# A change to a kernel

A Trainium2 kernel in raw Bass. Each change is traced through the code before it is run; then its result is given, and at the end why.

## The inputs

The reference program's inputs, by name, type and shape:

~~~text
x: float32 [4096, 128]
adj: float32 [4096, 4096]
L0_gnn_t: float32 []
L0_gnn_alpha: float32 []
L0_gnn_beta: float32 []
L1_gnn_kernel: float32 [128, 128]
L1_gnn_bias: float32 [128]
L1_gnn_beta: float32 [4096]
L2_gnn_W: float32 [128, 128]
L2_gnn_b: float32 [128]
L3_gnn_embed: float32 [128, 128]
L3_gnn_layer: float32 [256, 128]
L3_gnn_embed_bias: float32 [128]
L3_gnn_layer_bias: float32 [128]
~~~

## The kernel

This version passes the check below. Parts that the changes do not touch are left out, as marked.

~~~python
from contextlib import ExitStack
import concourse.bass as bass
from concourse import mybir
F32, F16 = mybir.dt.float32, mybir.dt.float16
U8, U16, F8 = mybir.dt.uint8, mybir.dt.uint16, mybir.dt.float8e4
ALU, ACT = mybir.AluOpType, mybir.ActivationFunctionType
N, D = 4096, 128
P = 128
NB = N // P
NP = NB // 2
BC = 4
NCH = NB // BC
CW = BC * P
HALF = N // 2
HPC = 2 * BC
TPH = HALF // 2 // P
NG = 4
GB = NB // NG
RING = 4
Z_AHEAD = 1
EARLY = 2
CAST_AT = [3 * m + r for m in range(HPC) for r in (1, 2)]
TURN_AT = [3 * m + 2 for m in range(HPC)]
PLACE_AT = [3 * m + 8 for m in range(HPC)]
HD_AT = [8 + 3 * m for m in range(NCH)]
H_SCALE = 4096.0
U_SCALE = 16384.0
A_BYTE = 64.0
A_VALUE = 2.0
E_SHIFT = 10.0
LN_EPS, COS_EPS, EPS = 1e-5, 1e-8, 1e-7
MAX_TANH = 1.0 - 1e-6
QUARTERS = ([(0, q) for q in range(7)] + [(1, q) for q in range(7)] + [(0, 7), (1, 7)]
            + [(c, q) for c in range(2, NCH) for q in range(8)])
QUARTERS_3 = ([(c, q) for q4 in ((0, 1, 2, 3), (4, 5), (6, 7)) for c in (0, 1, 2) for q in q4]
              + [(c, q) for c in range(3, NCH) for q in range(8)])
W_01 = [15, 21, 27, 33, 40, 48, 56, 64]
W_AFTER = (W_01, W_01, [15, 21, 29, 36, 47, 52, 63, 68], [19, 21, 28, 34, 41, 49, 57, 64])
T_AFTER = ([w + 5 for w in W_01], (), [20, 26, 37, 43, 54, 59, 70, 75], ())
V_AFTER = tuple([t + 1 for t in ts] for ts in T_AFTER)
def program(nc, x_in, adj, alpha, beta, l1_kernel, l1_bias, l1_beta, l2_w, l2_b, embed, layer,
            embed_bias, layer_bias, out):
    ctx = ExitStack()
    with ctx:
        def sb(name, shape, dt=F32):
            return ctx.enter_context(nc.sbuf_tensor(name, shape, dt))
        def sem(name):
            return ctx.enter_context(nc.semaphore(name))
        ds = bass.ds
        adj_t = sb("adj_t", [P, NP, N], U16)
        adj_u8 = adj_t[:, :, :].bitcast(U8).rearrange("p c (i t) -> p c i t", t=2)
        adj_f8 = adj_t[:, :, :].bitcast(F8).rearrange("p c (i t) -> p c i t", t=2)
        x = sb("x", [P, NB, D])
        LO, HI = 0, 1
        h_a = sb("h_a", [P, NB, 2, D + 2], F16)
        stage = sb("stage", [P, 2, HALF])
        h_c = stage[:, :, :].rearrange("p a n -> p (a n)").bitcast(F16).rearrange(
            "p (k r f) -> p k r f", r=2, f=D)
        u_t = sb("u_t", [P, 2, N], F16)
        hw = u_t[:, :, :].rearrange("p a n -> p (a n)").bitcast(F32).rearrange(
            "p (k f) -> p k f", f=D)
        bytes8 = sb("bytes8", [P, 2, HALF], U8)
        hd_f = bytes8[:, :, :].bitcast(F32)
        ez = sb("ez", [P, RING, CW])
        e_parts = sb("e_parts", [P, 2, RING, CW], F16)
        agg_sb = ez[:, 0, :]
        hf = ez[:, 1, :].rearrange("p (b f) -> p b f", f=D)
        g_f = ez[:, 2:4, :].rearrange("p a (b f) -> p (a b) f", f=D)
        ep = e_parts[:, :, :, :].rearrange("p a r n -> p (a r n)")
        hs = ep[:, 0:2 * CW].rearrange("p (b r f) -> p b r f", r=2, f=D)
        v0 = ep[:, 2 * CW:6 * CW].bitcast(F32).rearrange("p (b f) -> p b f", f=D)
        act_junk = ep[:, 6 * CW:8 * CW].bitcast(F32).rearrange("p (b f) -> p b f", f=D)
        tmp = bytes8[:, 0, :].bitcast(F32).rearrange("p (b f) -> p b f", f=D)
        ht_sb = bytes8[:, 1, :].bitcast(F32)
        h0f = adj_t[:, :, (NCH - 1) * CW:].bitcast(F32).rearrange("p c (t f) -> p c t f", t=2)
        u0f = adj_t[:, :, 5 * CW:6 * CW].bitcast(F32).rearrange("p c (t f) -> p c t f", t=2)
        u0p = adj_t[:, :, 6 * CW:7 * CW].bitcast(F16).rearrange("p c (t r f) -> p c t r f", r=2, t=2)
        kernel_sb = sb("kernel_sb", [D, D])
        w_sb = sb("w_sb", [D, D])
        embed_top = sb("embed_top", [D, 2, D])
        bot_ident = sb("bot_ident", [D, 2, D])
        ident32 = bot_ident[:, 1, :]
        ident16 = sb("ident16", [P, P], F16)
        ident16x2 = sb("ident16x2", [P, P], F16)
        bias_bc = sb("bias_bc", [P, 4, D])
        l1_bias_bc, l2_b_bc, eb_bc, lb_bc = (bias_bc[:, n, :] for n in range(4))
        scal = sb("scal", [P, 12])
        (alpha_c, beta_c, e_alpha, sig_c, sig_h, x_coef, beta_s, shift_c, y2_embed, y2_layer,
         neg_half, half) = (scal[:, n:n + 1] for n in range(12))
        deg_parts = sb("deg_parts", [P, NB, 4])
        cols = sb("cols", [P, 11, NB])
        (deg, dis, inv_deg, inv_beta, d2, l1b, rs0, nb0, sq_h, norm0, run0) = (
            cols[:, n, :] for n in range(11))
        st = sb("st", [P, GB, 6])
        mv = sb("mv", [P, BC, 2])
        mv0 = sb("mv0", [P, NB, 2])
        small = sb("small", [P, 4, BC])
        rec, ve, rs, nb = (small[:, n, :] for n in range(4))
        PB = 2 * BC
        hyp = sb("hyp", [P, 26, PB])
        (n_h, l_h, v_sq, n_v, v_y, a_c, b_c, at_n, at_o, at_t, at_u, at_l, at_w, th_q, th,
         th_a, th_x, x2, a_sq, n_a, n_h2, cat_sq, n_cat, tq, h2_sq, r_a) = (
            hyp[:, n, :] for n in range(26))
        ps_s = ctx.enter_context(nc.psum_tensor("ps_s", [P, 4, CW], F32))
        ps_acc = ctx.enter_context(nc.psum_tensor("ps_acc", [P, 2, CW], F32))
        ps_t = ctx.enter_context(nc.psum_tensor("ps_t", [P, 2, CW], F32))
        ps_t16 = ps_t[:, :, :].bitcast(F16)
        ps_s16 = ps_s[:, :, :].bitcast(F16)
        att_acc = ps_acc[:, :, :].rearrange("p k (b f) -> p (k b) f", b=2)
        w_out = ps_s[:, 0, :].rearrange("p (b f) -> p b f", f=D)
        w_out2 = ps_s[:, :, :].rearrange("p a (b r f) -> p (a b) r f", b=2, r=2)
        prep_out = ps_s[:, 2, :].rearrange("p (b f) -> p b f", f=D)
        prep_out2 = ps_s[:, 2:4, :].rearrange("p a (b r f) -> p (a b) r f", b=2, r=2)
        names = ("params_in stored cast_done turned adj_placed ident_ok sig_e col_ok "
                 "stats_ok rstd_ok scale_ok relu_ok hi_ok sq_ok norm_ok split0_ok u_hi_ok u_ok ut_ps ut_ok "
                 "s_done z_done exp_done ehi_done elo_done e_used acc_free "
                 "pow_in pow_ok hd_sum hd_hi hd_ok agg_done agg_out w_done l_stats l_rstd l_scale "
                 "l_relu l_split ht_ps ht_out prep_done bias_in hw_out x_done h_sq_in n_h_ok v_sq_in n_v_ok "
                 "h2_sq_in n_h2_ok a_sq_in n_a_ok cat_sq_in n_cat_ok "
                 "tanh_in tanh_out ln_in ln_out h2_ok v_ok v_out "
                 "split_g").split()
        S = {n: sem(n) for n in names}
        adj_in = [sem("adj_in0"), sem("adj_in1")]
        x_loaded = [sem(f"x_loaded{n}") for n in range(NG)]
        (params_in, stored, cast_done, turned, adj_placed, ident_ok, sig_e, col_ok,
         stats_ok, rstd_ok, scale_ok, relu_ok, hi_ok, sq_ok, norm_ok, split0_ok, u_hi_ok, u_ok, ut_ps, ut_ok,
         s_done, z_done, exp_done, ehi_done, elo_done, e_used, acc_free,
         pow_in, pow_ok, hd_sum, hd_hi, hd_ok, agg_done, agg_out, w_done, l_stats, l_rstd, l_scale,
         l_relu, l_split, ht_ps, ht_out, prep_done, bias_in, hw_out, x_done, h_sq_in, n_h_ok, v_sq_in, n_v_ok,
         h2_sq_in, n_h2_ok, a_sq_in, n_a_ok, cat_sq_in, n_cat_ok,
         tanh_in, tanh_out, ln_in, ln_out, h2_ok, v_ok, v_out,
         split_g) = (S[n] for n in names)
        adj_rows = adj.rearrange("(c p t) n -> p c t n", p=P, t=2)
        x_view = x_in.rearrange("(c p t) f -> p c t f", p=P, t=2)
        out_view = out.rearrange("(c p t) f -> p c t f", p=P, t=2)
        N_PARAMS = 12
        def parts_of(buf):
            return h_c if buf else h_a[:, :, :, 0:D]
        def hd_of(m):
            return hd_f[:, m % 2, :].rearrange("p (b f) -> p b f", f=D)
        def pairs(ap):
            return ap.rearrange("p (c t) f -> p c t f", t=2)
        block = ctx.enter_context(nc.Block())
        @block.sync
        def _(sp):
# ... lines 146 to 153 left out
            with sp.Fori(0, NCH) as i:
                for m in range(HPC):
                    hh, b = m // BC, m % BC
                    sp.wait_ge(cast_done, HPC * i + m + 1)
                    sp.dma_start(stage[:, m % 2, :],
                                 adj_rows[:, ds(2 * i + b // 2, 1), b % 2, hh * HALF:(hh + 1) * HALF]
                                 .rearrange("p a n -> p (a n)")).then_inc(adj_in[m % 2], 16)
            with sp.Fori(0, NCH) as m:
                sp.wait_ge(x_done, m + 1)
                sp.dma_start(out_view[:, ds(2 * m, 2), :, :], pairs(x[:, ds(BC * m, BC), :])
                             ).then_inc(stored, 16)
            sp.wait_ge(stored, 16 * NCH)
        @block.gpsimd
        def _(pool):
# ... lines 168 to 180 left out
            def power(col, e):
                return g.tensor_tensor(col, col, e.broadcast_to(col.shape), ALU.pow)
            for n in range(NG):
                pool.wait_ge(stats_ok, n + 1)
                power(rs0[:, GB * n:GB * (n + 1)], neg_half).then_inc(rstd_ok, 1)
            def quarter(buf, q):
                return buf[:, 2 * q:2 * q + 2]
            def low_u(q):
                pool.wait_ge(u_hi_ok, q + 1)
                g.tensor_tensor(quarter(u0p, q)[:, :, :, LO, :], quarter(u0f, q),
                                quarter(u0p, q)[:, :, :, HI, :], ALU.subtract).then_inc(u_ok, 1)
            for n in range(NG):
                cols_n = slice(GB * n, GB * (n + 1))
                pool.wait_ge(sq_ok, n + 1)
                g.tensor_tensor(norm0[:, cols_n], sq_h[:, cols_n], half.broadcast_to([P, GB]),
                                ALU.pow).then_inc(norm_ok, 1)
                if n:
# ... lines 198 to 207 left out
            def low_part(s, base):
                pool.wait_ge(ehi_done, base + s + 1)
                g.tensor_tensor(e_parts[:, LO, s % RING, :], ez[:, s % RING, :],
                                e_parts[:, HI, s % RING, :], ALU.subtract).then_inc(elo_done, 1)
            def root_degree(i):
                pool.wait_ge(pow_in, i + 1)
                power(dis[:, ds(BC * i, BC)], neg_half).then_inc(pow_ok, 1)
            with pool.Fori(0, NCH - 1) as i:
                for s in range(NB):
# ... lines 217 to 225 left out
            def rstd(at):
                pool.wait_ge(l_stats, at + 1)
                power(ve, neg_half).then_inc(l_rstd, 1)
            def root(src, dst, ready, done, count):
                pool.wait_ge(ready, count)
                g.tensor_tensor(dst, src, half.broadcast_to(dst.shape), ALU.pow).then_inc(done, 1)
            def of_chunk(cols, par):
                return cols[:, BC * par:BC * (par + 1)]
            with pool.Fori(0, NCH) as m:
                rstd(m)
                pool.wait_ge(l_relu, m + 1)
                g.tensor_tensor(x[:, ds(BC * m, BC), :], x[:, ds(BC * m, BC), :],
                                l1_bias_bc.unsqueeze(1).broadcast_to([P, BC, D]), ALU.add
                                ).then_inc(bias_in, 1)
            with pool.Fori(0, NCH) as m:
                rstd(NCH + m)
            def root_h(m, par):
                root(sq_h[:, ds(BC * m, BC)], of_chunk(n_h, par), h_sq_in, n_h_ok, m + 1)
            def root_v(at, par):
                root(of_chunk(v_sq, par), of_chunk(n_v, par), v_sq_in, n_v_ok, at + 1)
            def roots_of_pair(i):
                for par in (0, 1):
                    root_v(2 * i + par, par)
                for par in (0, 1):
                    root(of_chunk(h2_sq, par), of_chunk(n_h2, par), h2_sq_in, n_h2_ok,
                         2 * i + par + 1)
# ... lines 252 to 268 left out
        def _(act):
            a = nc.scalar
            one = lambda v: v.rearrange("(a n) -> a n", a=1).broadcast_to([P, v.shape[0]])
            for dst, src in ((alpha_c, one(alpha)), (beta_c, one(beta)),
                             (kernel_sb[:, :], l1_kernel), (w_sb[:, :], l2_w),
# ... lines 274 to 280 left out
            def cast_quarter(i, m, r):
                hh, b = m // BC, m % BC
                if r == 0:
                    act.wait_ge(adj_in[m % 2], (HPC // 2 * i + m // 2 + 1) * 16)
                    act.wait_ge(turned, HPC * i + m + 1)
                cut = slice(HALF // 2 * r, HALF // 2 * (r + 1))
                last = a.activation(bytes8[:, m % 2, cut], stage[:, m % 2, cut], ACT.Copy,
                                    scale=A_BYTE,
                                    accum_out=deg_parts[:, ds(BC * i + b, 1), 2 * hh + r])
                if r:
                    last.then_inc(cast_done, 1)
            def cast_half(i, m):
                for r in range(2):
                    cast_quarter(i, m, r)
            def relu_group(n):
                act.wait_ge(scale_ok, n + 1)
                for k in range(GB * n, GB * (n + 1)):
                    last = a.activation(h0f[:, k // 2, k % 2, :], x[:, k, :], ACT.Relu,
                                        bias=nb0[:, k:k + 1], scale=rs0[:, k:k + 1])
                    if k % BC == BC - 1:
                        last.then_inc(relu_ok, 1)
            def put_ut(q):
                act.wait_ge(ut_ps, q + 1)
                a.activation(u_t[:, :, CW * q:CW * (q + 1)],
                             ps_s16[:, q % 4, :].rearrange("p (r i) -> p r i", r=2), ACT.Copy
                             ).then_inc(ut_ok, 1)
# ... lines 307 to 322 left out
            put_ut(7)
            def exp_step(s, base):
                act.wait_ge(z_done, base + s + 1)
                act.wait_ge(elo_done, base + s + 1)
                a.activation(ez[:, s % RING, :], ps_s[:, s % RING, :], ACT.Exp, scale=beta_s,
                             bias=shift_c).then_inc(exp_done, 1)
            act.wait_ge(col_ok, 1)
            with act.Fori(0, NCH - 1) as i:
                for s in range(NB):
                    exp_step(s, NB * i)
                    if s in CAST_AT:
                        m = CAST_AT.index(s)
                        cast_quarter(i + 1, m // 2, m % 2)
            for s in range(NB):
                exp_step(s, NB * (NCH - 1))
                if s in HD_AT:
                    m = HD_AT.index(s)
                    if m == 0:
                        act.wait_ge(pow_ok, NCH)
                    act.wait_ge(hd_sum, m + 1)
                    hd = hd_of(m)
                    for b in range(BC):
                        a.activation(hd[:, b, :], hd[:, b, :], ACT.Copy,
                                     scale=dis[:, BC * m + b:BC * m + b + 1])
                    act.drain()
                    a.activation(h_c[:, BC * m:BC * (m + 1), HI, :], hd, ACT.Copy
                                 ).then_inc(hd_hi, 1)
            def agg_evac(at, par, bank=None):
                act.wait_ge(agg_done, at + 1)
                act.wait_ge(w_done, at + 1)
                a.activation(agg_sb, ps_acc[:, par, :] if bank is None else bank, ACT.Copy,
                             scale=1.0 / (H_SCALE * A_VALUE)).then_inc(agg_out, 1)
            def relu_chunk(m, at):
                act.wait_ge(l_scale, at + 1)
                act.wait_ge(l_split, at + 1)
                for b in range(BC):
                    last = a.activation(hf[:, b, :], x[:, ds(BC * m + b, 1), :]
                                        .rearrange("p a f -> p (a f)"), ACT.Relu,
                                        bias=nb[:, b:b + 1], scale=rs[:, b:b + 1])
                last.then_inc(l_relu, 1)
            def ht_evac(at):
                act.wait_ge(ht_ps, at + 1)
                a.activation(ht_sb, ps_t[:, 0, :], ACT.Copy, scale=1.0 / H_SCALE
                             ).then_inc(ht_out, 1)
            with act.Fori(0, NCH // 2) as i:
                for par in range(2):
                    agg_evac(2 * i + par, par)
                    relu_chunk(2 * i + par, 2 * i + par)
                    ht_evac(2 * i + par)
            with act.Fori(0, NCH // 2) as i:
                for par in range(2):
                    agg_evac(NCH + 2 * i + par, par)
                    relu_chunk(2 * i + par, NCH + 2 * i + par)
            def squares(src, dst, scale=1.0, ready=None, count=0):
                act.drain()
                if ready is not None:
                    act.wait_ge(ready, count)
                for b in range(BC):
                    last = a.activation(act_junk[:, b, :], src(b), ACT.Square, scale=scale,
                                        accum_out=dst(b))
                return last
            def squares_h(m):
                squares(lambda b: hf[:, b, :], lambda b: sq_h[:, ds(BC * m + b, 1)],
                        scale=1.0 / H_SCALE).then_inc(h_sq_in, 1)
            def prep_evac(m, par):
                act.wait_ge(prep_done, NCH + m + 1)
                a.activation(v0[:, BC * par:BC * (par + 1), :], prep_out2[:, :, 0, :], ACT.Copy
                             ).then_inc(v_out, 1)
                squares(lambda b: prep_out2[:, b, 0, :],
                        lambda b: v_sq[:, BC * par + b:BC * par + b + 1]).then_inc(v_sq_in, 1)
                a.activation(hw[:, ds(BC * m, BC), :], prep_out2[:, :, 1, :], ACT.Copy
                             ).then_inc(hw_out, 1)
            def ln_step(k):
                act.wait_ge(ln_in, k)
                a.activation(at_l, at_u, ACT.Ln).then_inc(ln_out, 1)
            def tanh_step(k, src):
                act.wait_ge(tanh_in, k)
                a.activation(th, src, ACT.Tanh).then_inc(tanh_out, 1)
            def squares_h2(i):
                for par in range(2):
                    squares(lambda b: g_f[:, BC * par + b, :],
                            lambda b: h2_sq[:, BC * par + b:BC * par + b + 1],
                            ready=h2_ok, count=2 * i + par + 1
                            ).then_inc(h2_sq_in, 1)
            agg_evac(2 * NCH, 0)
            relu_chunk(0, 2 * NCH)
            squares_h(0)
            agg_evac(2 * NCH + 1, 1)
            ht_evac(NCH)
            relu_chunk(1, 2 * NCH + 1)
            prep_evac(0, 0)
            squares_h(1)
            with act.Fori(0, NCH // 2 - 1) as i:
                m = 2 * i + 2
                ht_evac(NCH + m - 1)
                prep_evac(m - 1, 1)
                ln_step(2 * i + 1)
                tanh_step(i + 1, n_v)
                agg_evac(2 * NCH + m, 0)
                squares_h2(i)
                ln_step(2 * i + 2)
                agg_evac(2 * NCH + m + 1, 1)
                relu_chunk(m, 2 * NCH + m)
                squares_h(m)
                ht_evac(NCH + m)
                relu_chunk(m + 1, 2 * NCH + m + 1)
                prep_evac(m, 0)
                squares_h(m + 1)
            i = NCH // 2 - 1
            ht_evac(2 * NCH - 1)
            prep_evac(NCH - 1, 1)
            ln_step(2 * i + 1)
            tanh_step(i + 1, n_v)
            squares_h2(i)
            ln_step(2 * i + 2)
            def layer3_pair(i, even_bank):
                for par in range(2):
                    agg_evac(3 * NCH + 2 * i + par, par, even_bank if par == 0 else None)
                    squares(lambda b: w_out2[:, BC * par + b, 1, :],
                            lambda b: a_sq[:, BC * par + b:BC * par + b + 1],
                            ready=w_done, count=3 * NCH + 2 * i + par + 2
                            ).then_inc(a_sq_in, 1)
                tanh_step(NCH // 2 + 2 * i + 1, n_a)
                for par in range(2):
                    squares(lambda b: v0[:, BC * par + b, :],
                            lambda b: v_sq[:, BC * par + b:BC * par + b + 1],
                            ready=v_ok, count=2 * i + par + 1
                            ).then_inc(v_sq_in, 1)
                ln_step(NCH + i + 1)
                tanh_step(NCH // 2 + 2 * i + 2, n_v)
            with act.Fori(0, NCH // 4) as j:
                layer3_pair(2 * j, ps_acc[:, 0, :])
                layer3_pair(2 * j + 1, ps_t[:, 1, :])
        @block.vector
        def _(dve):
            v = nc.vector
            def scale0(n):
                g = slice(GB * n, GB * (n + 1))
                dve.wait_ge(rstd_ok, n + 1)
                v.tensor_scalar(rs0[:, g], rs0[:, g], H_SCALE, None, ALU.mult)
                dve.drain()
                v.scalar_tensor_tensor(nb0[:, g], mv0[:, g, 0], -1.0, rs0[:, g], ALU.mult,
                                       ALU.mult).then_inc(scale_ok, 1)
            for n in range(NG):
                dve.wait_ge(x_loaded[n], 16)
                for k in range(GB):
                    v.bn_stats(st[:, k, :], x[:, GB * n + k, :])
                dve.drain()
                for k in range(GB):
                    v.bn_aggr(mv0[:, GB * n + k, :], st[:, k, :])
                dve.drain()
                v.tensor_scalar(rs0[:, GB * n:GB * (n + 1)], mv0[:, GB * n:GB * (n + 1), 1],
                                LN_EPS, None, ALU.add).then_inc(stats_ok, 1)
                if n:
                    scale0(n - 1)
            scale0(NG - 1)
            def high_h(n):
                for q in (2 * n, 2 * n + 1):
                    dve.wait_ge(relu_ok, q + 1)
                    dst = h_a[:, BC * q:BC * (q + 1), :, 0:D].rearrange(
                        "p (c t) r f -> p c t r f", t=2)
                    v.tensor_copy(dst[:, :, :, HI, :], h0f[:, 2 * q:2 * q + 2]
                                  ).then_inc(hi_ok, 1)
                    for b in range(BC):
                        k = BC * q + b
                        h = h0f[:, k // 2, k % 2, :]
                        last = v.scalar_tensor_tensor(g_f[:, k % GB, :], h,
                                                      1.0 / (H_SCALE * H_SCALE), h, ALU.mult,
                                                      ALU.mult, accum_out=sq_h[:, k:k + 1])
                last.then_inc(sq_ok, 1)
                dve.drain()
            run_pairs = run0.rearrange("p (c t) -> p c t", t=2)
            def high_u(n):
                g = slice(GB * n, GB * (n + 1))
                dve.wait_ge(norm_ok, n + 1)
                v.tensor_scalar(run0[:, g], norm0[:, g], COS_EPS, None, ALU.max)
                dve.drain()
                v.reciprocal(run0[:, g], run0[:, g])
                dve.drain()
                v.tensor_scalar(run0[:, g], run0[:, g], U_SCALE / H_SCALE, None, ALU.mult)
                dve.drain()
                quarters = [slice(2 * q, 2 * q + 2) for q in (2 * n, 2 * n + 1)]
                for cs in quarters:
                    v.tensor_tensor(u0f[:, cs], h0f[:, cs], run_pairs[:, cs, :].unsqueeze(3)
                                    .broadcast_to([P, 2, 2, D]), ALU.mult)
                dve.drain()
                for cs in quarters:
                    v.tensor_copy(u0p[:, cs, :, HI, :], u0f[:, cs]).then_inc(u_hi_ok, 1)
            def place(m, col, n):
                hh = m // BC
                dve.wait_ge(turned, n + 3)
                v.tensor_copy(adj_t[:, TPH * hh:TPH * (hh + 1), col],
                              ps_t16[:, m % 2, :].bitcast(U16).rearrange("p (c i) -> p c i", i=P)
                              ).then_inc(adj_placed, 1)
            def place_first(m):
                place(m, slice(P * (m % BC), P * (m % BC + 1)), m)
            def x_minus_h(c, blocks):
                v.scalar_tensor_tensor(pairs(x[:, blocks, :]), h0f[:, c, :, :], x_coef,
                                       pairs(x[:, blocks, :]), ALU.mult, ALU.add)
                dve.drain()
            high_h(0)
            for n in range(1, NG):
# ... lines 525 to 540 left out
            for n, (y, y2) in enumerate(((eb_bc, y2_embed), (lb_bc, y2_layer))):
                v.scalar_tensor_tensor(g_f[:, n, :], y, 1.0, y, ALU.mult, ALU.mult, accum_out=y2)
            dve.drain()
            for m in range(4, HPC):
                place_first(m)
            def z_step(s, base, col, chunk):
                if s % NB == 0:
                    dve.wait_ge(adj_placed, HPC * (chunk + 1) + 2)
                dve.wait_ge(s_done, base + s + 1)
                k = s % NB
                v.tensor_tensor(ps_s[:, s % RING, :], ps_s[:, s % RING, :],
                                adj_u8[:, k // 2, col, k % 2], ALU.mult).then_inc(z_done, 1)
            def high_part(s, base):
                dve.wait_ge(exp_done, base + s + RING + 1)
                dve.wait_ge(e_used, base + s + 1)
                v.tensor_copy(e_parts[:, HI, s % RING, :], ez[:, s % RING, :]
                              ).then_inc(ehi_done, 1)
            def att_tail(i):
                dve.wait_ge(e_used, NB * (i + 1) + RING)
                v.reciprocal(rec, att_acc[:, :, D])
                dve.drain()
                v.tensor_scalar(rec, rec, sig_h, None, ALU.mult)
                dve.drain()
                for b in range(BC):
                    xb = x[:, ds(BC * i + b, 1), :].rearrange("p a f -> p (a f)")
                    last = v.scalar_tensor_tensor(xb, att_acc[:, b, 0:D], rec[:, b:b + 1], xb,
                                                  ALU.mult, ALU.add)
                    if b % 2:
                        last.then_inc(acc_free, 1)
            def degrees(i):
                cut = ds(BC * i, BC)
                dve.wait_ge(adj_placed, HPC * (i + 1) + 2)
                v.tensor_reduce(deg[:, cut], deg_parts[:, cut, :], mybir.AxisListType.X,
                                ALU.add)
                dve.drain()
                v.tensor_scalar(deg[:, cut], deg[:, cut], 1.0 / A_BYTE, None, ALU.mult)
                dve.drain()
                v.tensor_scalar(dis[:, cut], deg[:, cut], 1.0, None, ALU.max
                                ).then_inc(pow_in, 1)
            def hd_low(m):
                dve.wait_ge(hd_hi, m + 1)
                dst = h_c[:, BC * m:BC * (m + 1), :, :]
                v.tensor_tensor(dst[:, :, LO, :], hd_of(m), dst[:, :, HI, :], ALU.subtract
                                ).then_inc(hd_ok, 1)
            for s in range(Z_AHEAD):
                z_step(s, 0, slice(0, CW), 0)
            for s in range(EARLY):
                z_step(s + Z_AHEAD, 0, slice(0, CW), 0)
                high_part(s, 0)
            x_minus_h(slice(NP - 2, NP), slice(NB - BC, NB))
            with dve.Fori(0, NCH - 1) as i:
                for s in range(EARLY, NB + EARLY):
                    if s in PLACE_AT:
                        m = PLACE_AT.index(s)
                        place(m, ds(CW * (i + 1) + P * (m % BC), P), HPC * (i + 1) + m)
                    z_s = s + Z_AHEAD
                    z_step(z_s, NB * i, ds(CW * (i + z_s // NB), CW), i + z_s // NB)
                    high_part(s, NB * i)
                    if s == 16:
                        degrees(i)
                    if s == EARLY + 2:
                        x_minus_h(ds(2 * i, 2), ds(BC * i, BC))
                att_tail(i)
            for s in range(EARLY, NB):
                if s + Z_AHEAD < NB:
                    z_step(s + Z_AHEAD, NB * (NCH - 1), slice(CW * (NCH - 1), N), NCH - 1)
                high_part(s, NB * (NCH - 1))
                if s == EARLY:
# ... lines 609 to 627 left out
            def update_x(col, src, m):
                for b in range(BC):
                    xb = x[:, ds(BC * m + b, 1), :].rearrange("p a f -> p (a f)")
                    v.scalar_tensor_tensor(xb, src[:, b, :], col[:, ds(BC * m + b, 1)], xb,
                                           ALU.mult, ALU.add)
                dve.drain()
            def norm_stats(m):
                for b in range(BC):
                    v.bn_stats(st[:, b, :], x[:, ds(BC * m + b, 1), :]
                               .rearrange("p a f -> p (a f)"))
                dve.drain()
                for b in range(BC):
                    v.bn_aggr(mv[:, b, :], st[:, b, :])
                dve.drain()
                v.tensor_scalar(ve, mv[:, :, 1], LN_EPS, None, ALU.add).then_inc(l_stats, 1)
            def norm_scale(L, m):
                dve.wait_ge(l_rstd, NCH * L + m + 1)
                if L == 1:
                    v.scalar_tensor_tensor(rs, ve, H_SCALE, d2[:, ds(BC * m, BC)],
                                           ALU.mult, ALU.mult)
                else:
                    v.tensor_scalar(rs, ve, H_SCALE, None, ALU.mult)
                dve.drain()
                v.scalar_tensor_tensor(nb, mv[:, :, 0], -1.0, rs, ALU.mult, ALU.mult
                                       ).then_inc(l_scale, 1)
            def split(dst, src, done):
                v.tensor_copy(dst[:, :, HI, :], src)
                dve.drain()
                v.tensor_tensor(dst[:, :, LO, :], src, dst[:, :, HI, :], ALU.subtract
                                ).then_inc(done, 1)
            def split_h(L, m):
                dve.wait_ge(l_relu, NCH * L + m + 1)
                split(hs if L == 2 else parts_of(L % 2)[:, ds(BC * m, BC), :, :], hf, l_split)
            dve.wait_ge(pow_ok, NCH + 1)
            with dve.Fori(0, NCH) as m:
# ... lines 663 to 676 left out
            def atanh_begin(n, factor):
                v.tensor_scalar(at_n, n, EPS, MAX_TANH, ALU.max, ALU.min)
                v.tensor_scalar(n, n, EPS, None, ALU.max)
                dve.drain()
                v.tensor_scalar(at_o, at_n, -1.0, 1.0, ALU.mult, ALU.add)
                dve.drain()
                v.reciprocal(at_o, at_o)
                dve.drain()
                v.scalar_tensor_tensor(at_t, at_n, 2.0, at_o, ALU.mult, ALU.mult)
                dve.drain()
                v.tensor_scalar(at_u, at_t, 1.0, None, ALU.add).then_inc(ln_in, 1)
                dve.drain()
                v.scalar_tensor_tensor(at_w, at_u, -1.0, n, ALU.add, ALU.mult)
                dve.drain()
                v.reciprocal(at_w, at_w)
                dve.drain()
                v.scalar_tensor_tensor(at_w, at_t, 0.5 * factor, at_w, ALU.mult, ALU.mult)
                dve.drain()
            def atanh_end(dst, k):
                dve.wait_ge(ln_out, k)
                v.tensor_tensor(dst, at_l, at_w, ALU.mult)
                dve.drain()
            def dot_with(y, ready, count):
                for par in range(2):
                    dve.wait_ge(ready, count + par + 1)
                    for b in range(BC * par, BC * (par + 1)):
                        v.scalar_tensor_tensor(tmp[:, b % BC, :], v0[:, b, :], 1.0, y,
                                               ALU.mult, ALU.mult, accum_out=v_y[:, b:b + 1])
                    dve.drain()
            def exp_map_add(scale, y2, at, k_tanh):
                dve.wait_ge(n_v_ok, at + 2)
                v.tensor_tensor(n_v, n_v, scale, ALU.mult)
                dve.drain()
                v.tensor_scalar(n_v, n_v, EPS, None, ALU.max).then_inc(tanh_in, 1)
                dve.drain()
                v.reciprocal(th_q, n_v)
                dve.drain()
                v.tensor_tensor(th_q, th_q, scale, ALU.mult)
                dve.drain()
                v.scalar_tensor_tensor(th_a, v_y, 2.0, th_q, ALU.mult, ALU.mult)
                v.tensor_tensor(th_x, v_sq, th_q, ALU.mult)
                dve.drain()
                v.tensor_tensor(th_x, th_x, th_q, ALU.mult)
                dve.drain()
                dve.wait_ge(tanh_out, k_tanh)
                v.tensor_tensor(th_q, th_q, th, ALU.mult)
                v.tensor_tensor(th_a, th_a, th, ALU.mult)
                v.tensor_tensor(th_x, th_x, th, ALU.mult)
                dve.drain()
                v.tensor_tensor(x2, th_x, th, ALU.mult)
                v.tensor_scalar(a_c, th_a, 1.0, None, ALU.add)
                dve.drain()
                v.scalar_tensor_tensor(b_c, x2, y2, a_c, ALU.mult, ALU.add)
                v.scalar_tensor_tensor(th_q, a_c, y2, th_q, ALU.add, ALU.mult)
                v.tensor_scalar(x2, x2, -1.0, 1.0, ALU.mult, ALU.add)
                dve.drain()
                v.tensor_scalar(b_c, b_c, EPS, None, ALU.max)
                dve.drain()
                v.reciprocal(b_c, b_c)
                dve.drain()
                v.tensor_tensor(a_c, th_q, b_c, ALU.mult)
                v.tensor_tensor(b_c, b_c, x2, ALU.mult)
                dve.drain()
            def layer2_x(m):
                dve.wait_ge(w_done, 2 * NCH + m + 2)
                for b in range(BC):
                    v.scalar_tensor_tensor(tmp[:, b, :], w_out[:, b, :],
                                           d2[:, ds(BC * m + b, 1)], l2_b_bc, ALU.mult, ALU.add)
                dve.drain()
                xc = x[:, ds(BC * m, BC), :]
                v.scalar_tensor_tensor(xc, tmp, 0.0, xc, ALU.max, ALU.add)
                dve.drain()
                norm_stats(m)
            def embed_begin(i):
                dve.wait_ge(n_h_ok, 2 * i + 2)
                atanh_begin(n_h, 1.0)
                atanh_end(l_h, 2 * i + 1)
                dot_with(eb_bc, v_out, 2 * i)
                exp_map_add(l_h, y2_embed, 2 * i, i + 1)
                for b in range(PB):
                    v.tensor_scalar(g_f[:, b, :], eb_bc, b_c[:, b:b + 1], None, ALU.mult)
                dve.drain()
                for b in range(PB):
                    last = v.scalar_tensor_tensor(g_f[:, b, :], v0[:, b, :], a_c[:, b:b + 1],
                                                  g_f[:, b, :], ALU.mult, ALU.add)
                    if b % BC == BC - 1:
                        last.then_inc(h2_ok, 1)
            def log_begin(i):
                dve.wait_ge(n_h2_ok, 2 * i + 2)
                atanh_begin(n_h2, H_SCALE)
            def log_end(i):
                atanh_end(l_h, 2 * i + 2)
                for par in range(2):
                    cut = slice(BC * par, BC * (par + 1))
                    v.tensor_tensor(g_f[:, cut, :], g_f[:, cut, :], l_h[:, cut].unsqueeze(2)
                                    .broadcast_to([P, BC, D]), ALU.mult)
                    dve.drain()
                    split(parts_of(0)[:, ds(BC * (2 * i + par), BC), :, :], g_f[:, cut, :],
                          split_g)
            for m in range(2):
                layer2_x(m)
                norm_scale(2, m)
                split_h(2, m)
            with dve.Fori(0, NCH // 2 - 1) as i:
                m = 2 * i + 2
                embed_begin(i)
                layer2_x(m)
                log_begin(i)
                norm_scale(2, m)
                log_end(i)
                split_h(2, m)
                layer2_x(m + 1)
                norm_scale(2, m + 1)
                split_h(2, m + 1)
            embed_begin(NCH // 2 - 1)
            log_begin(NCH // 2 - 1)
            log_end(NCH // 2 - 1)
            with dve.Fori(0, NCH // 2) as i:
                dve.wait_ge(n_a_ok, 2 * i + 2)
                v.tensor_scalar(n_a, n_a, EPS, None, ALU.max).then_inc(tanh_in, 1)
                dve.drain()
                v.reciprocal(r_a, n_a)
                dve.drain()
                v.tensor_tensor(cat_sq, r_a, r_a, ALU.mult)
                dve.drain()
                v.tensor_tensor(cat_sq, cat_sq, a_sq, ALU.mult)
                dve.drain()
                dve.wait_ge(tanh_out, NCH // 2 + 2 * i + 1)
                v.tensor_tensor(tq, th, r_a, ALU.mult)
                v.tensor_tensor(cat_sq, cat_sq, th, ALU.mult)
                dve.drain()
                v.tensor_tensor(cat_sq, cat_sq, th, ALU.mult)
                dve.drain()
                v.tensor_tensor(cat_sq, cat_sq, sq_h[:, ds(PB * i, PB)], ALU.add
                                ).then_inc(cat_sq_in, 1)
                for b in range(PB):
                    last = v.scalar_tensor_tensor(v0[:, b, :], w_out2[:, b, 0, :], tq[:, b:b + 1],
                                                  hw[:, ds(PB * i + b, 1), :]
                                                  .rearrange("p a f -> p (a f)"),
                                                  ALU.mult, ALU.add)
                    if b % BC == BC - 1:
                        last.then_inc(v_ok, 1)
                dve.drain()
                dve.wait_ge(n_cat_ok, i + 1)
                atanh_begin(n_cat, 1.0)
                dot_with(lb_bc, v_ok, 2 * i)
                atanh_end(l_h, NCH + i + 1)
                exp_map_add(l_h, y2_layer, NCH + 2 * i, NCH // 2 + 2 * i + 2)
                for par in range(2):
                    for b in range(BC * par, BC * (par + 1)):
                        xb = x[:, ds(PB * i + b, 1), :].rearrange("p a f -> p (a f)")
                        v.scalar_tensor_tensor(xb, lb_bc, b_c[:, b:b + 1], xb, ALU.mult, ALU.add)
                    dve.drain()
                    for b in range(BC * par, BC * (par + 1)):
                        xb = x[:, ds(PB * i + b, 1), :].rearrange("p a f -> p (a f)")
                        last = v.scalar_tensor_tensor(xb, v0[:, b, :], a_c[:, b:b + 1], xb,
                                                      ALU.mult, ALU.add)
                    last.then_inc(x_done, 1)
        @block.tensor
        def _(pe):
            t = nc.tensor
            pe.wait_ge(ident_ok, 10)
            def turn(m, half_no):
                pe.wait_ge(cast_done, half_no + 3)
                pe.wait_ge(adj_placed, half_no + 1)
                src = bytes8[:, m % 2, :].bitcast(F16)
                for c in range(TPH):
                    last = t.transpose(ps_t16[:, m % 2, P * c:P * (c + 1)],
                                       src[:, P * c:P * (c + 1)], ident16[:, :])
                last.then_inc(turned, 1)
            def turn_u(q):
                pe.wait_ge(u_ok, q + 1)
                if q >= 4:
                    pe.wait_ge(ut_ok, q - 3)
                dst = ps_s16[:, q % 4, :].rearrange("p (r i) -> p r i", r=2)
                for k in range(BC * q, BC * (q + 1)):
                    for r in (LO, HI):
                        last = t.transpose(dst[:, r, P * (k % BC):P * (k % BC + 1)],
                                           u0p[:, k // 2, k % 2, r, :], ident16[:, :])
                last.then_inc(ut_ps, 1)
            turn(0, 0)
            turn(1, 1)
            turn_u(0)
            turn_u(1)
            turn(2, 2)
            turn_u(2)
            turn_u(3)
            turn(3, 3)
            turn(4, 4)
            turn_u(4)
            turn_u(5)
            turn(5, 5)
            turn_u(6)
            turn_u(7)
            turn(6, 6)
            turn(7, 7)
            pe.wait_ge(ut_ok, NCH)
            def scores(s, base, col):
                pe.wait_ge(exp_done, base + s + 1)
                k = s % NB
                for n, (rj, ri) in enumerate(((HI, HI), (HI, LO), (LO, HI))):
                    last = t.matmul(ps_s[:, s % RING, :], u_t[:, rj, P * k:P * (k + 1)],
                                    u_t[:, ri, col], start=(n == 0), stop=(n == 2))
                last.then_inc(s_done, 1)
            def att_products(s, base, i):
                pe.wait_ge(elo_done, base + s + RING + 1)
                for b in range(BC):
# ... lines 884 to 894 left out
            for s in range(RING):
                scores(s, 0, slice(0, CW))
            with pe.Fori(0, NCH - 1) as i:
                for s in range(NB):
# ... lines 899 to 901 left out
                    s_s = s + RING
                    scores(s_s, NB * i, ds(CW * (i + s_s // NB), CW))
                    att_products(s, NB * i, i).then_inc(e_used, 1)
            base = NB * (NCH - 1)
            for s in range(NB):
                if s + RING < NB:
                    scores(s + RING, base, slice(CW * (NCH - 1), N))
                att_products(s, base, NCH - 1).then_inc(e_used, 1)
            pe.wait_ge(params_in, 16 * N_PARAMS)
            def aggregate(L, c, q):
                h = parts_of((L + 1) % 2)
                acc = ps_t[:, 1, :] if L == 3 and c % 4 == 2 else ps_acc[:, c % 2, :]
                if q == 0:
# ... lines 915 to 921 left out
                if c < (3 if L == 3 else 2):
                    ready, n = ((hd_ok, 0), (l_split, 1), (l_split, NCH + 1), (split_g, 0))[L]
                    pe.wait_ge(ready, n + q + 1)
                if L == 2 and q == NB // BC - 1:
# ... lines 926 to 960 left out
            def turn_h(L, m):
                pe.wait_ge(l_split, NCH * L + m + 2)
                for b in range(BC):
                    for r in (LO, HI):
                        src = hs[:, b, r, :] if L == 2 else parts_of(0)[:, BC * m + b, r, :]
                        last = t.matmul(ps_t[:, 0, P * b:P * (b + 1)], src, ident16[:, :],
                                        start=(r == LO), stop=(r == HI))
                last.then_inc(ht_ps, 1)
            def prepare(L, m):
                pe.wait_ge(ht_out, NCH * (L // 2) + m + 1)
                for b in range(BC):
                    if L == 0:
                        last = t.matmul(prep_out[:, b, :], ht_sb[:, P * b:P * (b + 1)],
                                        kernel_sb[:, :], start=True, stop=True)
                    else:
                        last = t.matmul(prep_out2[:, b, :, :], ht_sb[:, P * b:P * (b + 1)],
                                        embed_top[:, :, :], start=True, stop=True)
                last.then_inc(prep_done, 1)
            def small_steps(L, idx):
                for steps, after in ((weights, W_AFTER), (turn_h, T_AFTER), (prepare, V_AFTER)):
                    for m, at in enumerate(after[L]):
                        if at == idx:
                            steps(L, m)
# ... lines 984 to 991 left out
_INS = ["x", "adj", "L0_gnn_alpha", "L0_gnn_beta", "L1_gnn_kernel", "L1_gnn_bias", "L1_gnn_beta",
        "L2_gnn_W", "L2_gnn_b", "L3_gnn_embed", "L3_gnn_layer", "L3_gnn_embed_bias",
        "L3_gnn_layer_bias"]
def kernel(**inputs):
# ... lines 996 to 1000 left out
    for n in _INS:
# ... lines 1002 to 1004 left out
        args.append(nc.dram_tensor(f"in_{n}", v.shape, mybir.dt.from_np(v.dtype),
                                   kind="ExternalInput").ap())
    out = nc.dram_tensor("out_0", (N, D), F32, kind="ExternalOutput").ap()
# ... lines 1008 to 1011 left out
~~~

## The check

Each version is built for the chip and then run in the instruction-level simulator with its race detector on. The run must end, and the outputs must be finite and agree with the reference within bounds. A version can fail by a data race, a semaphore race, a deadlock, NaN or inf, wrong values, a read of memory that it has not written, or a refusal by the build. The simulator fills memory that was never written with NaN and refuses most reads of bytes that still belong to an earlier tile.

## Change 1, to the kernel above

~~~diff
--- before.py
+++ after.py
@@ -34,9 +34,10 @@
             + [(c, q) for c in range(2, NCH) for q in range(8)])
 QUARTERS_3 = ([(c, q) for q4 in ((0, 1, 2, 3), (4, 5), (6, 7)) for c in (0, 1, 2) for q in q4]
               + [(c, q) for c in range(3, NCH) for q in range(8)])
-W_01 = [15, 21, 27, 33, 40, 48, 56, 64]
-W_AFTER = (W_01, W_01, [15, 21, 29, 36, 47, 52, 63, 68], [19, 21, 28, 34, 41, 49, 57, 64])
-T_AFTER = ([w + 5 for w in W_01], (), [20, 26, 37, 43, 54, 59, 70, 75], ())
+W_0 = [15, 22, 29, 36, 43, 50, 57, 64]
+W_1 = [15, 21, 27, 33, 40, 48, 56, 64]
+W_AFTER = (W_0, W_1, [15, 20, 29, 35, 46, 51, 61, 67], [19, 21, 28, 34, 41, 49, 57, 64])
+T_AFTER = ([w + 6 for w in W_0], (), [20, 25, 36, 41, 52, 57, 68, 73], ())
 V_AFTER = tuple([t + 1 for t in ts] for ts in T_AFTER)
 def program(nc, x_in, adj, alpha, beta, l1_kernel, l1_bias, l1_beta, l2_w, l2_b, embed, layer,
             embed_bias, layer_bias, out):
@@ -410,13 +411,13 @@
             agg_evac(2 * NCH + 1, 1)
             ht_evac(NCH)
             relu_chunk(1, 2 * NCH + 1)
+            squares_h(1)
             prep_evac(0, 0)
-            squares_h(1)
             with act.Fori(0, NCH // 2 - 1) as i:
                 m = 2 * i + 2
                 ht_evac(NCH + m - 1)
+                ln_step(2 * i + 1)
                 prep_evac(m - 1, 1)
-                ln_step(2 * i + 1)
                 tanh_step(i + 1, n_v)
                 agg_evac(2 * NCH + m, 0)
                 squares_h2(i)
@@ -426,12 +427,12 @@
                 squares_h(m)
                 ht_evac(NCH + m)
                 relu_chunk(m + 1, 2 * NCH + m + 1)
+                squares_h(m + 1)
                 prep_evac(m, 0)
-                squares_h(m + 1)
             i = NCH // 2 - 1
             ht_evac(2 * NCH - 1)
+            ln_step(2 * i + 1)
             prep_evac(NCH - 1, 1)
-            ln_step(2 * i + 1)
             tanh_step(i + 1, n_v)
             squares_h2(i)
             ln_step(2 * i + 2)
@@ -764,15 +765,12 @@
             def log_begin(i):
                 dve.wait_ge(n_h2_ok, 2 * i + 2)
                 atanh_begin(n_h2, H_SCALE)
-            def log_end(i):
-                atanh_end(l_h, 2 * i + 2)
-                for par in range(2):
-                    cut = slice(BC * par, BC * (par + 1))
-                    v.tensor_tensor(g_f[:, cut, :], g_f[:, cut, :], l_h[:, cut].unsqueeze(2)
-                                    .broadcast_to([P, BC, D]), ALU.mult)
-                    dve.drain()
-                    split(parts_of(0)[:, ds(BC * (2 * i + par), BC), :, :], g_f[:, cut, :],
-                          split_g)
+            def log_end(i, par):
+                cut = slice(BC * par, BC * (par + 1))
+                v.tensor_tensor(g_f[:, cut, :], g_f[:, cut, :], l_h[:, cut].unsqueeze(2)
+                                .broadcast_to([P, BC, D]), ALU.mult)
+                dve.drain()
+                split(parts_of(0)[:, ds(BC * (2 * i + par), BC), :, :], g_f[:, cut, :], split_g)
             for m in range(2):
                 layer2_x(m)
                 norm_scale(2, m)
@@ -783,14 +781,18 @@
                 layer2_x(m)
                 log_begin(i)
                 norm_scale(2, m)
-                log_end(i)
+                atanh_end(l_h, 2 * i + 2)
                 split_h(2, m)
                 layer2_x(m + 1)
+                log_end(i, 0)
                 norm_scale(2, m + 1)
+                log_end(i, 1)
                 split_h(2, m + 1)
             embed_begin(NCH // 2 - 1)
             log_begin(NCH // 2 - 1)
-            log_end(NCH // 2 - 1)
+            atanh_end(l_h, NCH)
+            log_end(NCH // 2 - 1, 0)
+            log_end(NCH // 2 - 1, 1)
             with dve.Fori(0, NCH // 2) as i:
                 dve.wait_ge(n_a_ok, 2 * i + 2)
                 v.tensor_scalar(n_a, n_a, EPS, None, ALU.max).then_inc(tanh_in, 1)
~~~

### Trace

1. Hunks in order.
 - Tables: `W_01` becomes `W_0` (22, 29, 36, 43, 50, 57 inside) and `W_1` (the old numbers). The layer 2 row is [15,20,29,35,46,51,61,67]. `T_AFTER[0]` is 21,28,35,42,49,56,63,70, and layer 2 turns are 20,25,36,41,52,57,68,73. `V_AFTER` is T+1. These touch the PE order, `ps_s` banks 0, 2, 3, `ps_t` bank 0, and `w_done`, `ht_ps`, `prep_done`.
 - ACT prologue and loop end: `squares_h(odd)` goes before `prep_evac(even, 0)` (`hf`, `sq_h`, `act_junk`, `h_sq_in`, `v_sq_in`).
 - ACT loop head and tail: `ln_step(2i+1)` goes before `prep_evac(m-1, 1)`.
 - DVE: `log_end` loses its `atanh_end` and becomes one call per half. The loop now runs `atanh_end`, `split_h(m)`, `layer2_x(m+1)`, `log_end(i,0)`, `norm_scale(m+1)`, `log_end(i,1)`, `split_h(m+1)`. The tail passes `NCH`.

2. Left-out lines: the bodies of `weights` and most of `aggregate`, Pool lines 252-268, DVE lines 663-676, and the loop that calls `small_steps`. No verdict is drawn from them.

3. Layer 0 table. `QUARTERS` ends chunks 0 to 7 at indices 14, 15, 23, 31, 39, 47, 55, 63. `W_0` is 15, 22, 29, 36, 43, 50, 57, 64, so each `weights` follows its chunk. On ACT, `agg_evac(m+1)` follows `ht_evac(m)`, which needs `turn_h(m)` at `W_0[m]+6`, one index before `weights(m+1)`. The index shared by `weights(m+1)` and `prepare(m)` (22, 29, ...) runs weights first. The order is turn(m), weights(m+1), prepare(m). The old table gave the same at 20/21/21, 26/27/27 and 32/33/33; only the later old trips had prepare first. No new order kind appears there.

4. Accumulator banks in layer 0: chunk 4 starts at 32 in bank 0 and needs evacuation 2, hence weights(1) at 22. Chunk 7 starts at 56 and needs evacuation 5, hence weights(4) at 43. The last turn and prepare land at 70 and 71, inside layer 1's first seven or eight quarters. Layer 1's (0,7) at index 78 needs the last split, which turn 70 also awaits. No cycle appears.

5. Layer 2 table, first trips. Now weights(1) and turn(0) share index 20, and weights goes first. Before, turn(0) at 20 preceded weights(1) at 21. Does that lose a guard on `w_out`? Turn(0) waited `l_split`, which follows `layer2_x(0)` on DVE. Now weights(1) needs `agg_sb` from `agg_evac(2 * NCH + 1, 1)`. On ACT that comes after `relu_chunk(0, ...)`, which waits `l_scale`, produced after `layer2_x(0)` has drained. The guard survives through `l_scale`. Deadlock is also excluded: that evacuation stands before `ht_evac(NCH)`.

6. Middle trips.
 - weights(2) at 29 needs `agg_evac(18)`, after `ht_evac(9)` (turn 25) and `prep_evac(1,1)` (prepare 26).
 - weights(3) at 35 needs `agg_evac(19)`, after `ln_step(2)`, whose `ln_in` follows `layer2_x(2)` (weights(2) at 29). That also protects `w_out`.
 - weights(4) at 46 needs turn 41 and prepare 42; weights(5) at 51 needs weights(4).
 - Chunk 6 starts at 48 and needs `agg_evac(20)`; chunk 7 starts at 56 and needs `agg_evac(21)`. Both are reachable.

7. Last trips. weights(6) at 61 needs turn 57 and prepare 58. Layer 3 chunk 0 at 64 and chunk 1 at 68 need evacuations 22 and 23; the latter needs only weights(6). weights(7) is at 67, turns at 68 and 73, the last prepare at 74. Layer 3 quarters 4 and 5 start at 64+12 = 76, and await `split_g` 5 and 6, from `log_end(2, ·)` after `layer2_x(7)`, fed by 67. Quarters 6 and 7 start at 82 and need the tail only. Indices 64 to 75 need `split_g` up to 4, complete once `norm_scale(2,5)` and `log_end(1,1)` have run.

8. ACT: `squares_h(m + 1)` before `prep_evac(m, 0)`. It begins with `act.drain()`, so `hf` from `relu_chunk` and `act_junk` are settled; it waits on nothing new. `prep_evac` still drains before its own squares. Is `v0` safe? `prep_evac(m, 0)` overwrites blocks that `embed_begin(i)` reads; `squares_h2(i)` earlier waits `h2_ok` up to 2i+2.

9. The drain that stood between `prep_evac(even)` and the next `ht_evac` is gone. `prepare(m+1)` overwrites `prep_out2` and waits only `ht_out`. `ht_evac` follows the `hw` copy on ACT, and the Trainium skill's PSUM page states that the ScalarE queue is strict FIFO. The kernel relies on a later ACT completion covering earlier ones in `relu_chunk`, where only `last` increments for four writes. `ht_sb` is rewritten after `prep_evac` waited `prep_done`. This closes.

10. `ln_step(2i+1)` before `prep_evac(m-1,1)`. Can its producer need that evacuation? `ln_in` comes from `embed_begin(i)` after `n_h_ok` 2i+2 only; `dot_with` and `exp_map_add` await `v_out` and `n_v_ok` later. `n_h_ok` needs `squares_h(2i+1)`, now earlier, and Pool's `root_h`. Could Pool hold at `root_v(2i+1)` first? `roots_of_pair` joins the `root_v` calls with the `h2_sq` roots, and `h2_ok` needs `n_h_ok`; so `root_h(2i+1)` must stand before that function's call. A separate earlier `root_v` cannot be excluded from the unseen lines, but none is printed. No cycle follows.

11. DVE `log_end` split. `atanh_end(l_h, 2 * i + 2)` ends in a drain and `l_h` is next written in `embed_begin(i+1)`. `g_f` stays until then as well; ACT's read of it ended before `n_h2_ok`. The destination `parts_of(0)` is `h_a`, while layer 2 aggregates from `h_c`. `split_g` rises in chunk order, twice per pair. The tail's `NCH` is 8 = 2·3+2.

12. `norm_scale(2, m+1)` rewrites `rs` and `nb`: `split_h(2, m)` earlier waited `l_relu` for the previous user. `hs`: `split_h(2, m+1)` waits `l_relu`, and that relu follows `ht_evac(NCH + m)`, hence turn(m). `ps_t` bank 0 is guarded alike, since turn(m+1) awaits the later split. `hf` is guarded against the read in `split_h` by the `l_split` wait in `relu_chunk`. Values are unchanged.

13. Weighing: the riskiest new access is weights(1) into `w_out` ahead of turn(0), closed by `act.wait_ge(l_scale, at + 1)` before `agg_evac(2 * NCH + 1, 1)`. Next is the `prep_out2` overwrite, closed by `pe.wait_ge(ht_out, ...)`. The remaining doubt lies in unseen Pool order and `small_steps` bounds. The forecast is a pass.

Verdict before the run: it passes the check (chance of passing: 88 in 100).

### Result

The version passed the check.

## Why change 1 passed

A near version deadlocked:

~~~text
DeadlockException: Deadlock detected!
simulate(): machine quiescent with 7 timeline(s) still parked — deadlock:
  Core 0: PE waits for ACT, ACT waits for PE.
  The program has branches, so an instruction said to be still to come may never run.
  Core 0: PE is stuck at I-5374 (EventSemaphore, just before kernel.py:948): agg_out (Sem133) is 2 and must be >= 3. ACT I-1183 (Activation, kernel.py:353) adds 1 on each pass of its loop, and ACT is stuck in that loop at I-1268; 11 more instructions would add to it.
[cut]
~~~

From that version to this one:

~~~diff
--- before.py
+++ after.py
@@ -35,7 +35,8 @@
 QUARTERS_3 = ([(c, q) for q4 in ((0, 1, 2, 3), (4, 5), (6, 7)) for c in (0, 1, 2) for q in q4]
               + [(c, q) for c in range(3, NCH) for q in range(8)])
-W_01 = [15, 21, 27, 33, 40, 48, 56, 64]
-W_AFTER = (W_01, W_01, [15, 20, 29, 35, 46, 51, 61, 67], [19, 21, 28, 34, 41, 49, 57, 64])
-T_AFTER = ([20, 27, 33, 39, 45, 53, 61, 69], (), [20, 25, 36, 41, 52, 57, 68, 73], ())
+W_0 = [15, 22, 29, 36, 43, 50, 57, 64]
+W_1 = [15, 21, 27, 33, 40, 48, 56, 64]
+W_AFTER = (W_0, W_1, [15, 20, 29, 35, 46, 51, 61, 67], [19, 21, 28, 34, 41, 49, 57, 64])
+T_AFTER = ([w + 6 for w in W_0], (), [20, 25, 36, 41, 52, 57, 68, 73], ())
 V_AFTER = tuple([t + 1 for t in ts] for ts in T_AFTER)
 def program(nc, x_in, adj, alpha, beta, l1_kernel, l1_bias, l1_beta, l2_w, l2_b, embed, layer,
~~~

`W_AFTER` and `T_AFTER` could most easily have broken the schedule. `small_steps` tries `weights` before `turn_h` at a shared index. In layer 0, ACT runs `ht_evac(2 * i + par)` before the next `agg_evac`. So `weights(m+1)`, which waits `agg_out`, must come after `turn_h(m)` on PE. The ACT order and the order inside `small_steps` are printed; the body of `weights` is left out, and its wait on `agg_out` is read from the message.

`T_AFTER = ([w + 6 for w in W_0], ...` keeps it. The turns at 21, 28, 35, 42, 49, 56, 63 each stand one index before the weights at 22, 29, 36, 43, 50, 57, 64.

The near version put turn(1) and weights(2) both at 27 (turn(2) and weights(3) both at 33). PE therefore met weights(2) first and waited for a third evacuation: "agg_out (Sem133) is 2 and must be >= 3". ACT was held in the loop that makes that increment, likely in `ht_evac(1)`, whose `ht_ps` comes from turn(1), behind PE's wait.

Layer 2's shared index 20 is harmless: there `agg_evac(2 * NCH + 1, 1)` precedes `ht_evac(NCH)`.

The trace in hindsight. Step 3 decided it: it states that `agg_evac(m+1)` follows `ht_evac(m)`, and that the turn stands one index before the weights. Step 5 rightly separates layer 2's tie at 20. Step 4 names only weights(1) at 22 and weights(4) at 43 for evacuations 2 and 5; the same ACT order also requires turn(1) at 28 and turn(4) at 49, still before indices 32 and 56. Step 4's bank waits rest on left-out `aggregate` lines, step 10 partly on left-out Pool lines. The pass settles step 10's doubt about Pool order and step 13's about `small_steps` bounds, for the simulator; a chip run is not run.

To carry over. When a change retimes steps in an index table, check for every trip, ties included, that the step another engine must evacuate first stands ahead of the step that waits on that engine's later output, using the call order at a shared index.
